# A change to a kernel

A Trainium2 kernel in raw Bass. Each change is traced through the code before it is run; then its result is given, and at the end why.

## The inputs

From the reference program:

~~~python
kernel_name = 'mk_seq_preln_d1_jaxref_r4_172ec9'
_drawn_inputs = setup_inputs
def setup_inputs(seed: int=0):
    np.random.seed(seed)
    _w = jnp.asarray
    def _L0_attn_setup():
        import jax, jax.numpy as jnp
        import numpy as np
        NUM_HEADS = 16
        key = jax.random.key(seed)
        ks = jax.random.split(key, 5)
        B, N, C = (4, 512, 256)
        s = 0.02
        return {'x': jax.random.normal(ks[0], (B, N, C), jnp.float32), 'w_qkv': jax.random.normal(ks[1], (C, 3 * C), jnp.float32) * s, 'b_qkv': jnp.zeros((3 * C,), jnp.float32), 'w_proj': jax.random.normal(ks[2], (C, C), jnp.float32) * s, 'b_proj': jnp.zeros((C,), jnp.float32)}
    _L0_attn_in = _L0_attn_setup()
    def _L0_ffn_setup():
        import jax, jax.numpy as jnp
        import numpy as np
        B, S, H = (4, 512, 256)
        E, K = (8, 2)
        I_R, I_S = (4 * H, 8 * H)
        CAP_FACTOR = 1.25
        SCALE = 1.0
        key = jax.random.key(seed)
        ks = jax.random.split(key, 9)
        std = 0.02
        return {'x': jax.random.normal(ks[0], (B, S, H), jnp.float32), 'router_w': std * jax.random.normal(ks[1], (E, H), jnp.float32), 'rg': std * jax.random.normal(ks[2], (E, H, I_R), jnp.float32), 'ru': std * jax.random.normal(ks[3], (E, H, I_R), jnp.float32), 'rd': std * jax.random.normal(ks[4], (E, I_R, H), jnp.float32), 'sg': std * jax.random.normal(ks[5], (H, I_S), jnp.float32), 'su': std * jax.random.normal(ks[6], (H, I_S), jnp.float32), 'sd': std * jax.random.normal(ks[7], (I_S, H), jnp.float32)}
    _L0_ffn_in = _L0_ffn_setup()
    _d = {'L0_attn_x': _L0_attn_in['x'], 'L0_attn_w_qkv': _L0_attn_in['w_qkv'], 'L0_attn_b_qkv': _L0_attn_in['b_qkv'], 'L0_attn_w_proj': _L0_attn_in['w_proj'], 'L0_attn_b_proj': _L0_attn_in['b_proj'], 'L0_ffn_router_w': _L0_ffn_in['router_w'], 'L0_ffn_rg': _L0_ffn_in['rg'], 'L0_ffn_ru': _L0_ffn_in['ru'], 'L0_ffn_rd': _L0_ffn_in['rd'], 'L0_ffn_sg': _L0_ffn_in['sg'], 'L0_ffn_su': _L0_ffn_in['su'], 'L0_ffn_sd': _L0_ffn_in['sd']}
    _x0 = _d['L0_attn_x']
    _d['L0_attn_x'] = jax.random.normal(jax.random.fold_in(jax.random.key(seed), 1), (8, 512, 256), dtype=_x0.dtype)
    del _x0
    return _d
def setup_inputs(seed=0):
    import zlib
    import numpy as np
    out = dict(_drawn_inputs(seed))
    spreads = {'L0_attn_b_qkv': (0.0, 0.1), 'L0_attn_b_proj': (0.0, 0.1)}
    factors = {'L0_attn_w_qkv': 8.0,
     'L0_ffn_router_w': 3.384,
     'L0_ffn_rg': 3.016,
     'L0_ffn_ru': 2.978,
     'L0_ffn_rd': 2.975}
    for name, (base, spread) in spreads.items():
        noise = np.random.default_rng([zlib.crc32(name.encode()), seed]).standard_normal(out[name].shape)
        drawn = base * np.exp(spread * noise) if base else spread * noise
        out[name] = jnp.asarray(drawn.astype(out[name].dtype))
    for name, factor in factors.items():
        out[name] = (out[name] * factor).astype(out[name].dtype)
    return out
~~~

## The kernel

This version passes the check below. Parts that the changes do not touch are left out, as marked.

~~~python
from contextlib import ExitStack
import concourse.bass as bass
from concourse import mybir
F32 = mybir.dt.float32
F32R = mybir.dt.float32r
BF16 = mybir.dt.bfloat16
U32 = mybir.dt.uint32
ALU = mybir.AluOpType
ACT = mybir.ActivationFunctionType
AX = mybir.AxisListType
P = 128
NB, SEQ, C = 8, 512, 256
NH, HD = 16, 16
CT = C // P
TT = SEQ // P
KT = SEQ // P
GRP = 4
NG = NH // GRP
PAIRS = NH // 2
NE, IR, IS = 8, 4 * C, 8 * C
TOKENS = NB * SEQ
CAP = int(1.25 * TOKENS / NE)
SLOTS = NE * CAP
# ... lines 24 to 34 stand in the diff
PIECE = 3 * CT * IR // PIECES
def piece_parts(n):
    parts, at, end = [], n * PIECE, (n + 1) * PIECE
    while at < end:
        k, off = divmod(at, CT * IR)
        m = min(end - at, CT * IR - off)
        parts.append((k, slice(off, off + m)))
        at += m
    return parts
PARTS_BEFORE = [sum(len(piece_parts(m)) for m in range(n)) for n in range(PIECES + 1)]
PARTS = PARTS_BEFORE[PIECES]
def count(eng, value):
    return max(value, 0) if isinstance(value, int) else eng.to_reg(value)
def counts(eng, *values):
# ... lines 49 to 58 left out
def attention_block(nc, x, w_qkv, b_qkv, w_proj, b_proj, router_w, sg, su, sd,
                    x1_dram, x2t_dram, slots_dram, rows_dram, recip_dram, keep):
    with ExitStack() as ctx:
# ... lines 62 to 68 left out
        before = sb("before", [P, P], BF16)
        ones = sb("ones", [P, P], BF16)
        expert_no = sb("expert_no", [P, TT, NE])
        rank = sb("rank", [P, TT, NE])
# ... lines 73 to 78 left out
        q_st = keep["w_hi"][0][0][:].rearrange("p (h n) -> p h n", n=SEQ), keep["w_hi"][0][1][:].rearrange("p (h n) -> p h n", n=SEQ)
        k_st = keep["w_lo"][0][0][:].rearrange("p (h n) -> p h n", n=SEQ), keep["w_lo"][0][1][:].rearrange("p (h n) -> p h n", n=SEQ)
        qk_hi = keep["w_hi"][0][2][:].rearrange("p (m n) -> p m n", n=SEQ)
        qk_lo = keep["w_lo"][0][2][:].rearrange("p (m n) -> p m n", n=SEQ)
# ... lines 83 to 94 left out
        v_aug = sb("v_aug", [P, KT, NH, 2 * HD])
# ... lines 96 to 100 left out
        den = sb("den", [P, HD])
        rden = sb("rden", [P, HD])
# ... lines 103 to 115 left out
        lg = sb("lg", [P, TT, NE])
        top = sb("top", [P, 2, TT])
        gap = sb("gap", [P, 2, TT])
        best = sb("best", [P, TT])
        key = sb("key", [P, TT, NE])
        chosen = sb("chosen", [P, 2, TT * NE])
        mask = sb("mask", [P, TT * NE], BF16)
# ... lines 123 to 136 left out
        dve_consts = sem("dve_consts")
# ... lines 138 to 194 left out
        logits_read = sem("logits_read")
        choice_steps = sem("choice_steps")
        gap_known = sem("gap_known")
        gap_exp_done = sem("gap_exp_done")
        mask_done = sem("mask_done")
# ... lines 200 to 209 left out
        def _(sp):
            sp.dma_start(xs, xv[0]).then_inc(x_loaded, DMA)
            sp.dma_start(wq_raw, w_qkv.rearrange("(c p) n -> p c n", p=P)).then_inc(wq_loaded, DMA)
            for m in range(4):
                first = (m % 2) * C + (m // 2) * P
                for j in range(2):
                    sp.dma_start(bias_qk[j:P:2, m:m + 1],
                                 b_qkv[first:first + P].rearrange("(r j d a) -> j r d a", j=2, d=HD, a=1)[j]
                                 ).then_inc(bias_loaded, DMA)
            for t in range(2):
                sp.dma_start(bias_v[:, t, :], b_qkv[2 * C:3 * C].partition_broadcast(P)).then_inc(bias_loaded, DMA)
            sp.dma_start(rw_raw[:], router_w).then_inc(rw_loaded, DMA)
            sp.wait_ge(wp_zeroed, 1)
            wpv = w_proj.rearrange("(g j d) n -> j d g n", g=NG, j=GRP)
            for j in range(GRP):
                sp.dma_start(wp[32 * j:32 * j + HD, :, :], wpv[j]).then_inc(wp_loaded, DMA)
            sp.dma_start(wp[HD:HD + 1, 0, :], b_proj.rearrange("(a n) -> a n", a=1)).then_inc(wp_loaded, DMA)
            def load_pair(i, c):
                n, cc = i + c // PAIRS, c % PAIRS
                tile, row, half, ring = cc // 4, 32 * (cc % 4), (c % 4) // 2, 2 * (c % 2)
                tile_split, old_waited, old_used = counts(
                    sp, 4 * n + 2 * (tile + 1), 8 * (PAIRS * i + c) - 15, 8 * (PAIRS * i + c) - 24)
# ... lines 232 to 240 stand in the diff
            def load_max(i, c):
# ... lines 242 to 248 stand in the diff
                sp.wait_ge(o_copied, count(sp, NG * i + g + 1))
                sp.dma_start(den[:], o_sb[HD:P:32, g % 2, :]).then_inc(den_loaded, DMA)
            def store_recip(i, g):
                sp.wait_ge(den_inverted, count(sp, NG * i + g + 1))
                sp.dma_start(recip_dram[g % 2].rearrange("j (a n) -> (j a) n", n=HD), rden[:]).then_inc(recip_stored, DMA)
            def load_recip(i, g):
                stored, used = counts(sp, DMA * (NG * i + g + 1), NG * i + g)
                sp.wait_ge(recip_stored, stored)
                sp.wait_ge(heads_done, used)
                sp.dma_start(r_wide[:], recip_dram[g % 2].rearrange("j (a n) -> j a n", a=1).to_broadcast([GRP, 32, SEQ])
                             ).then_inc(recip_loaded, DMA)
            def store_x1(n):
                sp.wait_ge(x1_done, count(sp, 2 * n + 2))
# ... lines 262 to 273 left out
            def body(i, first, last, more_x):
                for s in range(NH):
                    g, j = s // GRP, s % GRP
                    if s % 2 == 0:
                        if not (last and s // 2 + 3 >= PAIRS):
                            load_pair(i, s // 2 + 3)
                    if j == 0 and (not first or g >= 2):
                        load_den(i, g - 2)
                    if s % 2 == 0 and not (last and s // 2 + 1 >= PAIRS):
                        load_max(i, s // 2 + 1)
                    if not first or g >= 2:
                        if j == 1:
                            store_recip(i, g - 2)
                        if j == 2:
                            load_recip(i, g - 2)
                    if s == 5 and more_x:
# ... lines 290 to 300 stand in the diff
            body(0, True, False, True)
            with sp.Fori(1, NB - 2) as i:
                body(i, False, False, True)
            body(NB - 2, False, False, False)
            body(NB - 1, False, True, False)
            sp.wait_ge(v_copied, NG * NB)
            sp.wait_ge(xt_ready, CT * NB)
            sp.wait_ge(rows_zeroed, DMA * ZERO_STORES)
            for dst, src in zip(keep["raw"][0], (sg.rearrange("(c p) n -> p c n", p=P)[:, :, 0:IR],
                                                 su.rearrange("(c p) n -> p c n", p=P)[:, :, 0:IR],
                                                 sd.rearrange("(f p) n -> p f n", p=P)[:, 0:FT, :])):
                sp.dma_start(dst[:], src).then_inc(keep["raw_loaded"], DMA)
            for g in (2, 3):
# ... lines 314 to 321 left out
        def _(pool):
# ... lines 323 to 329 left out
            pool.iota(rank[:], pattern=[[0, TT], [-1, NE]], base=NE, channel_multiplier=0,
# ... lines 331 to 346 left out
            def rms_of(n):
# ... lines 348 to 350 left out
                pool.tensor_scalar(ms[:], ssq[:], 1.0 / C, RMS_EPS, ALU.mult, ALU.add).then_inc(ms_done, 1)
                pool.wait_ge(ms_done, count(pool, n + 1))
                pool.tensor_tensor(rrms[:], ms[:], minus_half[:], ALU.pow).then_inc(rms_done, 1)
            def normalise_heads(i, g):
# ... lines 355 to 357 left out
                pool.tensor_tensor(heads[:, g % NG, :], o_sb[:, g % 2, :], r_wide[:], ALU.mult).then_inc(heads_done, 1)
# ... lines 359 to 394 left out
        def _(act):
            act.wait_ge(wq_loaded, DMA)
            for c in range(CT):
                for part in range(2):
                    src = wq_raw[:, c, part * C:(part + 1) * C].rearrange("p (r j d) -> p r d j", j=2, d=HD)
                    dst = wq_hi[:, c, part * C:(part + 1) * C].rearrange("p (r d j) -> p r d j", j=2, d=HD)
# ... lines 401 to 405 left out
            def qk_hi_part(n, m):
                ready, left = counts(act, 4 * n + m + 1, 8 * (PAIRS * (n - 1) + 4 * (m // 2) + 3) + 1)
                act.wait_ge(qk_ready, ready)
                act.wait_ge(s_max_ready, left)
                act.activation(qk_hi[:, m, :], m_ps[:], ACT.Identity, bias=bias_qk[:, m:m + 1]).then_inc(qk_hi_done, 1)
            def mt_hi_part(i, c):
                ready, used = counts(act, PAIRS * i + c + 1, 8 * (PAIRS * i + c) - 15)
# ... lines 413 to 434 left out
            def x2t_part(n, c):
                ready, stored, used = counts(act, CT * n + c + 1, DMA * n, n)
                act.wait_ge(x2t_ready, ready)
                act.wait_ge(x2t_stored, stored)
                act.wait_ge(logits_ready, used)
                act.activation(x2t[:, c, :], m_ps[:], ACT.Copy).then_inc(x2t_copied, 1)
            def copy_logits(n):
                act.wait_ge(logits_ready, count(act, n + 1))
                act.activation(lgt[:], m_ps[:, 0:P], ACT.Copy).then_inc(lgt_copied, 1)
            def gap_exp(n):
                act.wait_ge(gap_known, count(act, n + 1))
                act.activation(gap[:, 1, :], gap[:, 0, :], ACT.Exp).then_inc(gap_exp_done, 1)
            def body(i, first, last):
                for s in range(NH):
# ... lines 449 to 455 stand in the diff
                    if s % 2 == 0 and not (last and s == 14):
                        mt_hi_part(i, s // 2 + 1)
                    if not last:
                        if s in XT_SLOTS:
                            xt_hi_part(i + 1, XT_SLOTS.index(s))
# ... lines 461 to 475 stand in the diff
            act.wait_ge(bias_loaded, DMA * 10)
            for m in range(4):
                qk_hi_part(0, m)
            mt_hi_part(0, 0)
            body(0, True, False)
            with act.Fori(1, NB - 1) as i:
                body(i, False, False)
            body(NB - 1, False, True)
            copy_o(NB - 1, 2)
            copy_o(NB - 1, 3)
            act.wait_ge(s_exp_ready, KT * NH * NB)
            act.wait_ge(keep["raw_loaded"], 3 * DMA)
            for n in range(PIECES):
                for k, cols in piece_parts(n):
                    act.activation(keep["w_hi"][0][k][:, cols], flat(keep["raw"][0][k])[:, cols],
                                   ACT.Copy).then_inc(keep["w_hi_done"], 1)
            squares(NB - 1)
            x2t_part(NB - 1, 0)
            x2t_part(NB - 1, 1)
            copy_logits(NB - 1)
            gap_exp(NB - 1)
        @block.vector
        def _(dve):
# ... lines 499 to 506 stand in the diff
                for t in range(TT):
                    dve.bn_stats(st[:, t, :], src[:, t, :]).then_inc(steps, 1)
                made, known = counts(dve, 7, 2 * TT * n + TT)
                dve.wait_ge(dve_consts, made)
                dve.wait_ge(steps, known)
                for t in range(TT):
                    dve.bn_aggr(mv[:, t, :], st[:, t, :]).then_inc(steps, 1)
                dve.wait_ge(steps, count(dve, 2 * TT * n + 2 * TT))
                dve.tensor_scalar(mv[:, :, 1], mv[:, :, 1], LN_EPS, None, ALU.add).then_inc(stats, 1)
            def ln1_a(n):
                dve.wait_ge(x_loaded, count(dve, DMA * (n + 1)))
                ln_stats(n, xs, st1, mv1, ln1_steps, ln1_stats)
            def ln1_b(n):
                dve.wait_ge(ln1_rstd, count(dve, n + 1))
                for t in range(TT):
                    ins = dve.tensor_scalar(xn[:, t, :], xs[:, t, :], mv1[:, t, 0:1], rstd1[:, t:t + 1],
                                            ALU.subtract, ALU.mult)
                ins.then_inc(ln1_done, 1)
            def xt_lo_part(n, c):
                dve.wait_ge(xt_hi_done, count(dve, CT * n + c + 1))
                dve.tensor_tensor(xt_lo[:, c, :], m_ps[:], xt_hi[:, c, :].bitcast(F32),
                                  ALU.subtract).then_inc(xt_split, 1)
            def qk_lo_part(n, m):
                dve.wait_ge(qk_hi_done, count(dve, 4 * n + m + 1))
                dve.scalar_tensor_tensor(out=qk_lo[:, m, :], in0=m_ps[:], scalar=bias_qk[:, m:m + 1],
                                         in1=qk_hi[:, m, :].bitcast(F32), op0=ALU.add,
                                         op1=ALU.subtract).then_inc(qk_split, 1)
            def v_part(n, t):
# ... lines 535 to 537 left out
                dve.tensor_tensor(v_new[:, 2 * t:2 * t + 2, :], m_ps[:].rearrange("p (t c) -> p t c", t=2),
                                  bias_v[:], ALU.add).then_inc(v_biased, 1)
            def v_copy(n, g):
# ... lines 541 to 543 left out
                dve.tensor_copy(v_aug[:, :, GRP * g:GRP * g + GRP, 0:HD],
                                v_new[:, :, 64 * g:64 * g + 64].rearrange("p t (h d) -> p t h d", h=GRP)
                                ).then_inc(v_copied, 1)
            def row_max(i, s, q):
                dve.wait_ge(s_max_ready, count(dve, TT * (NH * i + s) + q + 1))
                dve.tensor_reduce(mx[:, (s // 2) % 2, TT * (s % 2) + q:TT * (s % 2) + q + 1], s_max[q][:],
                                  AX.X, ALU.max).then_inc(max_done, 1)
            def mt_lo_part(i, c):
                dve.wait_ge(mt_hi_done, count(dve, PAIRS * i + c + 1))
                dve.tensor_tensor(mt_lo[:, c % 2, :], m_ps[0:2 * TT, 0:P], mt_hi[:, c % 2, :].bitcast(F32),
                                  ALU.subtract).then_inc(mt_split, 1)
# ... lines 555 to 559 left out
            def add_x(n, t):
# ... lines 561 to 564 left out
                dve.tensor_tensor(part, m_ps[:].rearrange("p (t c) -> p t c", t=2), part, ALU.add).then_inc(x1_done, 1)
            def ln2_a(n):
                dve.wait_ge(x1_done, count(dve, 2 * n + 2))
                ln_stats(n, xr, st2, mv2, ln2_steps, ln2_stats)
            def ln2_b(n):
                ready, sent = counts(dve, n + 1, DMA * 2 * TT * n)
                dve.wait_ge(ln2_rstd, ready)
                dve.wait_ge(rows_sent, sent)
                for t in range(TT):
                    ins = dve.tensor_scalar(xn2[:, t, :], xr[:, t, :], mv2[:, t, 0:1], rstd2[:, t:t + 1],
                                            ALU.subtract, ALU.mult)
                ins.then_inc(ln2_done, 1)
            def over_experts(ap):
                return ap.rearrange("p (t a) -> p t a", a=1).to_broadcast([P, TT, NE])
            def for_both(tensor):
                return tensor[:].rearrange("p (a t) e -> p a (t e)", a=1).to_broadcast([P, 2, TT * NE])
            def by_expert(ap):
                return ap.rearrange("p (t e) -> p t e", e=NE)
            def read_logits(n):
                ready, known = counts(dve, n + 1, n + 1)
                dve.wait_ge(lg_ready, ready)
# ... lines 586 to 612 stand in the diff
                dve.wait_ge(pos_ready, count(dve, n + 1))
                for t in range(TT):
                    dve.tensor_tensor(pos[:, t, :], m_ps[:, NE * t:NE * t + NE], base[:], ALU.add).then_inc(slot_steps, 1)
                    dve.tensor_tensor(base[:], base[:], m_ps[:, NE * (TT + t):NE * (TT + t) + NE],
                                      ALU.add).then_inc(slot_steps, 1)
                    done = done + 2
                    dve.wait_ge(slot_steps, count(dve, done))
                dve.scalar_tensor_tensor(out=slot_all[:], in0=expert_no[:], scalar=float(CAP), in1=pos[:],
                                         op0=ALU.mult, op1=ALU.add).then_inc(pos_read, 1)
            def number(n):
                done = SLOT_STEPS * n + 2 * TT
                dve.wait_ge(pos_read, count(dve, n + 1))
                dve.tensor_tensor(picks[:], chosen[:], for_both(pos), ALU.mult).then_inc(slot_steps, 1)
                dve.wait_ge(slot_steps, count(dve, done + 1))
                dve.tensor_reduce(place[:], picks[:].rearrange("p k (t e) -> p k t e", e=NE), AX.X,
                                  ALU.add).then_inc(slot_steps, 1)
                dve.wait_ge(slot_steps, count(dve, done + 2))
                dve.tensor_tensor(picks[:], chosen[:], for_both(slot_all), ALU.mult).then_inc(slot_steps, 1)
                dve.wait_ge(slot_steps, count(dve, done + 3))
                dve.tensor_reduce(slot[:], picks[:].rearrange("p k (t e) -> p k t e", e=NE), AX.X,
                                  ALU.add).then_inc(slot_steps, 1)
                dve.tensor_scalar(place[:], place[:], float(CAP), None, ALU.is_lt).then_inc(slot_steps, 1)
                dve.wait_ge(slot_steps, count(dve, done + 5))
                dve.scalar_tensor_tensor(out=slot[:], in0=slot[:], scalar=-float(SLOTS), in1=place[:],
                                         op0=ALU.add, op1=ALU.mult).then_inc(slot_steps, 1)
                dve.wait_ge(slot_steps, count(dve, done + 6))
                dve.tensor_scalar(slot[:], slot[:], float(SLOTS), None, ALU.add).then_inc(slot_steps, 1)
                sent, last = counts(dve, DMA * 2 * TT * n, done + 7)
                dve.wait_ge(rows_sent, sent)
                dve.wait_ge(slot_steps, last)
# ... lines 643 to 648 stand in the diff
                dve.reciprocal(share[:, 0, :], total[:]).then_inc(slot_steps, 1)
                dve.wait_ge(slot_steps, count(dve, done + 10))
                dve.tensor_tensor(share[:, 1, :], gap[:, 1, :], share[:, 0, :], ALU.mult).then_inc(slot_steps, 1)
                dve.wait_ge(slot_steps, count(dve, done + 11))
                dve.tensor_tensor(keep["choice_w"][:, bass.ds(n, 1), :, :].rearrange("p n k t -> p (n k) t"),
                                  share[:], place[:], ALU.mult).then_inc(slot_steps, 1)
            SLOT_STEPS = 2 * TT + 12
            def body(i, first, last):
                for s in range(NH):
                    g, j = s // GRP, s % GRP
                    later_max = not (last and s + GRP >= NH)
                    if later_max:
                        row_max(i, s + GRP, 0)
                        row_max(i, s + GRP, 1)
                    if s % 2 == 0 and not (last and s == 14):
                        mt_lo_part(i, s // 2 + 1)
# ... lines 665 to 674 stand in the diff
                    if not first:
                        if s == 1:
                            for gg in range(3):
                                v_copy(i, gg)
                        if s == 5:
# ... lines 680 to 691 stand in the diff
                        if s == 3:
                            ln1_b(i + 1)
                        if s in XT_SLOTS:
                            xt_lo_part(i + 1, XT_SLOTS.index(s))
                        if s in QK_SLOTS:
# ... lines 697 to 704 stand in the diff
                for part in range(2):
                    dve.wait_ge(wq_hi_done, 3 * c + part + 1)
                    src = wq_raw[:, c, part * C:(part + 1) * C].rearrange("p (r j d) -> p r d j", j=2, d=HD)
                    hi = wq_hi[:, c, part * C:(part + 1) * C].rearrange("p (r d j) -> p r d j", j=2, d=HD)
                    lo = wq_lo[:, c, part * C:(part + 1) * C].rearrange("p (r d j) -> p r d j", j=2, d=HD)
                    dve.tensor_tensor(lo, src, hi.bitcast(F32), ALU.subtract).then_inc(wq_lo_done, 1)
                dve.wait_ge(wq_hi_done, 3 * c + 3)
                dve.tensor_tensor(wq_lo[:, c, 2 * C:], wq_raw[:, c, 2 * C:], wq_hi[:, c, 2 * C:].bitcast(F32),
                                  ALU.subtract).then_inc(wq_lo_done, 1)
            dve.wait_ge(rwt_ready, 1)
            dve.tensor_copy(rwt[:, :, 0:NE], m_ps[:, 0:CT * NE].rearrange("p (c e) -> p c e", c=CT)).then_inc(rwt_copied, 1)
            dve.wait_ge(bias_loaded, DMA * 10)
            xt_lo_part(0, 0)
            xt_lo_part(0, 1)
# ... lines 719 to 722 left out
            dve.wait_ge(dve_consts, 7)
# ... lines 724 to 729 left out
                    mt_lo_part(0, 0)
            body(0, True, False)
            with dve.Fori(1, NB - 1) as i:
                body(i, False, False)
            body(NB - 1, False, True)
            invert_den(NB - 1, 2)
            invert_den(NB - 1, 3)
            for n in range(PIECES):
                for m, (k, cols) in enumerate(piece_parts(n)):
                    dve.wait_ge(keep["w_hi_done"], PARTS_BEFORE[n] + m + 1)
                    dve.tensor_tensor(keep["w_lo"][0][k][:, cols], flat(keep["raw"][0][k])[:, cols],
                                      keep["w_hi"][0][k][:, cols].bitcast(F32), ALU.subtract).then_inc(keep["w_split"], 1)
            add_x(NB - 1, 0)
            add_x(NB - 1, 1)
# ... lines 744 to 752 stand in the diff
            def front_xt(n, c):
                ready, emptied = counts(pe, n + 1, bank.value)
                pe.wait_ge(ln1_done, ready)
                pe.wait_ge(bank.sem, emptied)
                for t in range(TT):
                    ins = pe.transpose(m_ps[:, P * t:P * t + P], xn[:, t, P * c:P * c + P], ident[:])
                ins.then_inc(xt_ready, 1)
                bank.is_(xt_split, CT * n + c + 1)
            def front_qk(n, m):
                split, emptied = counts(pe, CT * n + CT, bank.value)
                pe.wait_ge(xt_split, split)
                pe.wait_ge(bank.sem, emptied)
                cols = slice((m % 2) * C + (m // 2) * P, (m % 2) * C + (m // 2) * P + P)
                parts = [(w[:, c, cols], xp[:, c, :]) for c in range(CT)
                         for w, xp in ((wq_hi, xt_hi), (wq_hi, xt_lo), (wq_lo, xt_hi))]
                for k, (w, xp) in enumerate(parts):
                    ins = pe.matmul(m_ps[:], w, xp, start=(k == 0), stop=(k == len(parts) - 1))
                ins.then_inc(qk_ready, 1)
                bank.is_(qk_split, 4 * n + m + 1)
            def front_v(n, h):
                pe.wait_ge(bank.sem, count(pe, bank.value))
                for t in (2 * h, 2 * h + 1):
                    out = m_ps[:, C * (t % 2):C * (t % 2) + C]
                    parts = [(xp[:, c, P * t:P * t + P], w[:, c, 2 * C:]) for c in range(CT)
                             for xp, w in ((xt_hi, wq_hi), (xt_hi, wq_lo), (xt_lo, wq_hi))]
                    for k, (xp, w) in enumerate(parts):
                        ins = pe.matmul(out, xp, w, start=(k == 0), stop=(k == len(parts) - 1))
                ins.then_inc(v_ready, 1)
# ... lines 781 to 787 stand in the diff
                half, ring = (s // 4) % 2, s % 4
                pe.matmul(s_max[q][:], q_st[half][0:ROWS_MAX, ring, P * q:P * q + P],
                          k_st[half][0:ROWS_MAX, ring, :], start=True, stop=True).then_inc(s_max_ready, 1)
            def scores_exp(i, s, k):
                read, loaded = counts(pe, KT * (NH * i + s) + k - 1, 2 * DMA * ((PAIRS // 2) * i + s // 4 + 1))
                if k == 0 and s % 2 == 0:
                    pe.wait_ge(max_loaded[(s // 2) % 2], loaded)
                pe.wait_ge(exp_done, read)
                half, ring = (s // 4) % 2, s % 4
                pe.matmul(s_exp[k % 2][:], k_st[half][0:ROWS_EXP, ring, P * k:P * k + P],
                          q_st[half][0:ROWS_EXP, ring, :], start=True, stop=True).then_inc(s_exp_ready, 1)
            def pv(i, g, k):
                if k == 0:
# ... lines 801 to 809 left out
            def max_t(i, c):
                reduced, emptied = counts(pe, 2 * TT * (PAIRS * i + c + 1), bank.value)
# ... lines 812 to 814 left out
                bank.is_(mt_split, PAIRS * i + c + 1)
# ... lines 816 to 825 left out
            def back_xt(n, c):
                normal, emptied = counts(pe, n + 1, bank.value)
                pe.wait_ge(ln2_done, normal)
                pe.wait_ge(bank.sem, emptied)
                for t in range(TT):
                    ins = pe.transpose(m_ps[:, P * t:P * t + P], xn2[:, t, P * c:P * c + P], ident[:])
                ins.then_inc(x2t_ready, 1)
                bank.is_(x2t_copied, CT * n + c + 1)
# ... lines 834 to 841 left out
                ins.then_inc(logits_ready, 1)
            def logits_t(n):
                pe.wait_ge(lgt_copied, count(pe, n + 1))
                pe.transpose(m_ps[:, 0:P], lgt[:], ident[:]).then_inc(lg_ready, 1)
                bank.is_(logits_read, n + 1)
            def positions(n):
                known, emptied = counts(pe, n + 1, bank.value)
                pe.wait_ge(mask_done, known)
                pe.wait_ge(bank.sem, emptied)
                pe.matmul(m_ps[:, 0:TT * NE], before[:], mask[:], start=True, stop=True)
                pe.matmul(m_ps[:, TT * NE:2 * TT * NE], ones[:], mask[:], start=True, stop=True).then_inc(pos_ready, 1)
                bank.is_(pos_read, n + 1)
            def body(i, first, last):
# ... lines 855 to 865 stand in the diff
                            scores_max(i, s + GRP, q)
                        if q == 2:
                            if s % 2 == 0 and not (last and s == 14):
                                max_t(i, s // 2 + 1)
                            if later_max:
                                scores_max(i, s + GRP, 2)
                            if not (first and s < GRP):
                                pv(i, s // GRP - 1, s % GRP)
                            if not last:
                                if s in XT_SLOTS:
                                    front_xt(i + 1, XT_SLOTS.index(s))
                                if s in QK_SLOTS:
                                    front_qk(i + 1, QK_SLOTS.index(s))
                                if s in V_SLOTS:
                                    front_v(i + 1, V_SLOTS.index(s))
# ... lines 881 to 889 stand in the diff
                        scores_exp(i, s, q)
            pe.wait_ge(consts_made, 9)
            pe.wait_ge(rw_loaded, DMA)
            for c in range(CT):
                ins = pe.transpose(m_ps[:, NE * c:NE * c + NE], rw_raw[:, P * c:P * c + P], ident[0:NE, 0:NE])
            ins.then_inc(rwt_ready, 1)
            bank.is_(rwt_copied, 1)
            front_xt(0, 0)
            front_xt(0, 1)
            pe.wait_ge(wq_lo_done, 3 * CT)
            for m in range(4):
                front_qk(0, m)
            front_v(0, 0)
            front_v(0, 1)
            pe.wait_ge(dve_consts, 7)
# ... lines 905 to 920 left out
            back_xt(NB - 1, 0)
            back_xt(NB - 1, 1)
# ... lines 923 to 942 left out
        tile(None if first else Tile("first", 2 * n - 1), a, b, 0, (), None)
        tile(a, b, Tile("expert", 0) if last else Tile("first", 2 * n + 2), 1, range(PIECES) if last else (), 1)
    def experts(n, first, last):
        before = Tile("first", NB - 1) if first else Tile("expert", 2 * n - 1, 1, 1)
# ... lines 947 to 962 left out
def ffn_block(nc, sg, su, sd, rg, ru, rd, x1_dram, x2t_dram, slots_dram, rows_dram, keep, out):
    assert sum(SPLIT) == CAP and NB % 2 == 0 and NE % 2 == 0
    with ExitStack() as ctx:
# ... lines 966 to 1056 left out
            load_tile(Tile("first", 0))
# ... lines 1058 to 1113 left out
            tile_hi_part(Tile("first", 0), 0)
            all_tiles(act, tile)
        @block.vector
        def _(dve):
            def tile_lo_part(t, parity):
                for c in range(CT):
                    dve.wait_ge(tile_hi, count(dve, CT * t.no + c + 1))
                    src = y_ps[parity][:, SEQ * c:SEQ * c + t.cols] if t.kind == "expert" else xt[:, c, :]
                    dve.tensor_tensor(t_lo[parity][:, c, 0:t.cols], src, t_hi[parity][:, c, 0:t.cols].bitcast(F32),
                                      ALU.subtract).then_inc(tile_split, 1)
            def finish(t, parity):
# ... lines 1125 to 1130 left out
                elif t.kind == "first":
                    dve.wait_ge(x1_loaded, count(dve, DMA * (t.index + 1)))
                    dve.tensor_tensor(ys[parity][:], y, x1[:], ALU.add).then_inc(y_done, 1)
                else:
                    dve.wait_ge(x1_loaded, count(dve, DMA * (NB + t.index + 1)))
                    dve.tensor_tensor(ys[parity][:], y, x1[:], ALU.add).then_inc(y_read, 1)
# ... lines 1137 to 1139 left out
                    for k in range(2):
                        for r in range(TT):
                            ins = dve.scalar_tensor_tensor(out=ys[parity][:, r, :], in0=picked[:, k, r, :],
                                                           scalar=pick_w[:, k, r:r + 1], in1=ys[parity][:, r, :],
                                                           op0=ALU.mult, op1=ALU.add)
# ... lines 1145 to 1150 left out
            def tile(before, t, after, parity, pieces, job):
                per_step = len(pieces) // FT
                for f in range(FT):
                    no = FT * t.no + f
                    dve.wait_ge(silu_done, count(dve, no + 1))
                    dve.tensor_tensor(hid[f % 4][:, 0:t.cols], up[f % 2][:, 0:t.cols], hid[f % 4][:, 0:t.cols],
                                      ALU.mult).then_inc(hid_done, 1)
                    for n in pieces[per_step * f:per_step * (f + 1)]:
                        for m, (k, cols) in enumerate(piece_parts(n)):
                            dve.wait_ge(w_hi_done, count(dve, PARTS * job + PARTS_BEFORE[n] + m + 1))
                            dve.tensor_tensor(w_lo[1 - t.set][k][:, cols], flat(raw[1 - t.set][k])[:, cols],
                                              w_hi[1 - t.set][k][:, cols].bitcast(F32), ALU.subtract).then_inc(w_split, 1)
                    dve.wait_ge(hid_hi, count(dve, no + 1))
                    dve.tensor_tensor(h_lo[f % 4][:, 0:t.cols], hid[f % 4][:, 0:t.cols],
                                      h_hi[f % 4][:, 0:t.cols].bitcast(F32), ALU.subtract).then_inc(hid_split, 1)
# ... lines 1166 to 1169 left out
            tile_lo_part(Tile("first", 0), 0)
# ... lines 1171 to 1225 left out
def program(nc, x, w_qkv, b_qkv, w_proj, b_proj, router_w, rg, ru, rd, sg, su, sd, out):
# ... lines 1227 to 1231 left out
    with ExitStack() as ctx:
# ... lines 1233 to 1242 left out
        for name in ("raw_loaded", "w_hi_done", "w_split"):
            keep[name] = ctx.enter_context(nc.semaphore(name))
# ... lines 1245 to 1263 left out
~~~

## The check

Each version is built for the chip and then run in the instruction-level simulator with its race detector on. The run must end, and the outputs must be finite and agree with the reference within bounds. A version can fail by a data race, a semaphore race, a deadlock, NaN or inf, wrong values, a read of memory that it has not written, or a refusal by the build. The simulator fills memory that was never written with NaN and refuses most reads of bytes that still belong to an earlier tile.

## Change 1, to the kernel above

~~~diff
--- before.py
+++ after.py
@@ -24,11 +24,10 @@
 LN_EPS = 1e-5
 RMS_EPS = 1.1920928955078125e-07
 SCALE = HD ** -0.5
-STACK = 4 * HD
-ROWS_MAX = STACK + 1
-ROWS_EXP = STACK + 3
+ROWS_MAX = 65
+ROWS_EXP = ROWS_MAX + 2
 FT = IR // P
-XT_SLOTS, QK_SLOTS, V_SLOTS, PROJ_SLOTS = (4, 5), (6, 7, 13, 15), (10, 14), (8, 9)
+XT_SLOTS, QK_SLOTS, V_SLOTS, PROJ_SLOTS = (4, 5), (6, 9, 12, 15), (13, 14), (7, 8)
 ZERO_STORES = SLOTS // P // 4 + 1
 DMA = 16
 PIECES = 2 * FT
@@ -232,9 +231,7 @@
                 sp.wait_ge(qk_split, tile_split)
                 sp.wait_ge(s_max_ready, old_waited)
                 sp.wait_ge(s_exp_ready, old_used)
-                for r in range(4):
-                    q_part = (qk_hi, qk_hi, qk_lo, qk_lo)[r]
-                    k_part = (qk_hi, qk_lo, qk_hi, qk_lo)[r]
+                for r, q_part, k_part in ((0, qk_hi, qk_hi), (1, qk_hi, qk_lo), (2, qk_lo, qk_hi)):
                     for to, part, m in ((q_st, q_part, 2 * tile), (k_st, k_part, 2 * tile + 1)):
                         sp.dma_start(to[half][HD * r:HD * r + HD, ring:ring + 2, :].bitcast(F32),
                                      part[row:row + 32, m, :].bitcast(F32)).then_inc(pair_loaded[c % 2], DMA)
@@ -242,7 +239,7 @@
                 half, ring = (c % 4) // 2, 2 * (c % 2)
                 sp.wait_ge(mt_split, count(sp, PAIRS * i + c + 1))
                 for r, part in enumerate((mt_hi, mt_lo)):
-                    row = STACK + 1 + r
+                    row = ROWS_MAX + r
                     sp.dma_start(q_st[half][row:row + 1, ring:ring + 2, :].bitcast(F32),
                                  part[:, c % 2, :].bitcast(F32)).then_inc(max_loaded[c % 2], DMA)
             def load_den(i, g):
@@ -290,11 +287,12 @@
                         load_x(i + 2)
                     if s == 10 and not first:
                         store_x1(i - 1)
-                    if s == 13 and not first:
+                    if s == 12 and not first:
                         store_x2t(i - 1)
                     if s == 14:
                         load_xr(i)
             load_x(1)
+            sp.wait_ge(dve_consts, 7)
             for c in range(3):
                 load_pair(0, c)
             load_max(0, 0)
@@ -449,7 +447,7 @@
                     g = s // GRP
                     if s % GRP == 0 and (not first or g >= 2):
                         copy_o(i, g - 2)
-                    if s == 12 and not first:
+                    if s == 11 and not first:
                         x2t_part(i - 1, 1)
                     exps(i, s, 0)
                     exps(i, s, 1)
@@ -461,15 +459,15 @@
                         if s in QK_SLOTS:
                             qk_hi_part(i + 1, QK_SLOTS.index(s))
                     if not first:
+                        if s == 10:
+                            x2t_part(i - 1, 0)
                         if s == 11:
-                            x2t_part(i - 1, 0)
-                        if s == 12:
                             copy_logits(i - 1)
                         if s == 14:
                             gap_exp(i - 1)
                     exps(i, s, 2)
                     exps(i, s, 3)
-                    if s == 11 and not first:
+                    if s == 10 and not first:
                         squares(i - 1)
             xt_hi_part(0, 0)
             xt_hi_part(0, 1)
@@ -499,8 +497,8 @@
             dve.memset(wp[:], 0.0).then_inc(wp_zeroed, 1)
             dve.memset(rwt[:], 0.0).then_inc(dve_consts, 1)
             for h in range(2):
-                dve.memset(q_st[h][STACK:STACK + 32, :, :].bitcast(F32), 0.0).then_inc(dve_consts, 1)
-                dve.memset(k_st[h][STACK:STACK + 32, :, :].bitcast(F32), -1.0).then_inc(dve_consts, 1)
+                dve.memset(q_st[h][0:96, :, :].bitcast(F32), 0.0).then_inc(dve_consts, 1)
+                dve.memset(k_st[h][0:96, :, :].bitcast(F32), -1.0).then_inc(dve_consts, 1)
             dve.memset(v_aug[:], 1.0).then_inc(dve_consts, 1)
             dve.memset(base[:], 0.0).then_inc(dve_consts, 1)
             def ln_stats(n, src, st, mv, steps, stats):
@@ -586,27 +584,29 @@
                 dve.wait_ge(rms_done, known)
                 dve.tensor_tensor(lg[:], m_ps[:, 0:P].rearrange("p (t e) -> p t e", t=TT)[:, :, 0:NE],
                                   over_experts(rrms[:]), ALU.mult).then_inc(logits_read, 1)
-            def choose(n):
-                dve.wait_ge(logits_read, count(dve, n + 1))
-                for k in range(2):
-                    done = CHOICE_STEPS * n + 6 * k
-                    dve.tensor_reduce(top[:, k, :], lg[:], AX.X, ALU.max).then_inc(choice_steps, 1)
-                    dve.wait_ge(choice_steps, count(dve, done + 1))
-                    dve.tensor_tensor(key[:], lg[:], over_experts(top[:, k, :]), ALU.is_equal).then_inc(choice_steps, 1)
-                    dve.wait_ge(choice_steps, count(dve, done + 2))
-                    dve.tensor_tensor(key[:], key[:], rank[:], ALU.mult).then_inc(choice_steps, 1)
-                    dve.wait_ge(choice_steps, count(dve, done + 3))
-                    dve.tensor_reduce(best[:], key[:], AX.X, ALU.max).then_inc(choice_steps, 1)
-                    dve.wait_ge(choice_steps, count(dve, done + 4))
-                    dve.tensor_tensor(by_expert(chosen[:, k, :]), key[:], over_experts(best[:]),
-                                      ALU.is_equal).then_inc(choice_steps, 1)
-                    dve.wait_ge(choice_steps, count(dve, done + 5))
-                    if k == 0:
-                        dve.scalar_tensor_tensor(out=lg[:], in0=by_expert(chosen[:, 0, :]), scalar=-3.0e38, in1=lg[:],
-                                                 op0=ALU.mult, op1=ALU.add).then_inc(choice_steps, 1)
-                        dve.wait_ge(choice_steps, count(dve, done + 6))
-                dve.tensor_tensor(mask[:], chosen[:, 0, :], chosen[:, 1, :], ALU.add).then_inc(mask_done, 1)
-                dve.tensor_tensor(gap[:, 0, :], top[:, 1, :], top[:, 0, :], ALU.subtract).then_inc(gap_known, 1)
+            def choose(n, k):
+                done = CHOICE_STEPS * n + 6 * k
+                if k == 0:
+                    dve.wait_ge(logits_read, count(dve, n + 1))
+                else:
+                    dve.wait_ge(choice_steps, count(dve, done))
+                dve.tensor_reduce(top[:, k, :], lg[:], AX.X, ALU.max).then_inc(choice_steps, 1)
+                dve.wait_ge(choice_steps, count(dve, done + 1))
+                dve.tensor_tensor(key[:], lg[:], over_experts(top[:, k, :]), ALU.is_equal).then_inc(choice_steps, 1)
+                dve.wait_ge(choice_steps, count(dve, done + 2))
+                dve.tensor_tensor(key[:], key[:], rank[:], ALU.mult).then_inc(choice_steps, 1)
+                dve.wait_ge(choice_steps, count(dve, done + 3))
+                dve.tensor_reduce(best[:], key[:], AX.X, ALU.max).then_inc(choice_steps, 1)
+                dve.wait_ge(choice_steps, count(dve, done + 4))
+                dve.tensor_tensor(by_expert(chosen[:, k, :]), key[:], over_experts(best[:]),
+                                  ALU.is_equal).then_inc(choice_steps, 1)
+                dve.wait_ge(choice_steps, count(dve, done + 5))
+                if k == 0:
+                    dve.scalar_tensor_tensor(out=lg[:], in0=by_expert(chosen[:, 0, :]), scalar=-3.0e38, in1=lg[:],
+                                             op0=ALU.mult, op1=ALU.add).then_inc(choice_steps, 1)
+                else:
+                    dve.tensor_tensor(mask[:], chosen[:, 0, :], chosen[:, 1, :], ALU.add).then_inc(mask_done, 1)
+                    dve.tensor_tensor(gap[:, 0, :], top[:, 1, :], top[:, 0, :], ALU.subtract).then_inc(gap_known, 1)
             CHOICE_STEPS = 11
             def read_positions(n):
                 done = SLOT_STEPS * n
@@ -643,6 +643,8 @@
                 dve.tensor_copy(row_no[:], slot[:]).then_inc(rows_known, 1)
                 dve.tensor_copy(keep["row_no"][:, bass.ds(n, 1), :, :].rearrange("p n k t -> p (n k) t"),
                                 slot[:]).then_inc(slot_steps, 1)
+            def weigh(n):
+                done = SLOT_STEPS * n + 2 * TT
                 dve.wait_ge(gap_exp_done, count(dve, n + 1))
                 dve.tensor_scalar(total[:], gap[:, 1, :], 1.0, None, ALU.add).then_inc(slot_steps, 1)
                 dve.wait_ge(slot_steps, count(dve, done + 9))
@@ -665,10 +667,14 @@
                     if j == 1 and (not first or g >= 2):
                         invert_den(i, g - 2)
                     if not first:
+                        if s == 12:
+                            read_logits(i - 1)
                         if s == 13:
-                            read_logits(i - 1)
+                            choose(i - 1, 1)
+                        if s == 14:
+                            read_positions(i - 1)
                         if s == 15:
-                            read_positions(i - 1)
+                            weigh(i - 1)
                     if later_max:
                         row_max(i, s + GRP, 2)
                         row_max(i, s + GRP, 3)
@@ -680,12 +686,14 @@
                             v_copy(i, 3)
                         if s in PROJ_SLOTS:
                             add_x(i - 1, PROJ_SLOTS.index(s))
+                        if s == 8:
+                            ln2_a(i - 1)
                         if s == 9:
-                            ln2_a(i - 1)
-                        if s == 10:
                             ln2_b(i - 1)
-                        if s == 13:
-                            choose(i - 1)
+                        if s == 12:
+                            choose(i - 1, 0)
+                        if s == 14:
+                            number(i - 1)
                     if not last:
                         if s == 2:
                             ln1_a(i + 1)
@@ -697,8 +705,6 @@
                             qk_lo_part(i + 1, QK_SLOTS.index(s))
                         if s in V_SLOTS:
                             v_part(i + 1, V_SLOTS.index(s))
-                    if s == 15 and not first:
-                        number(i - 1)
             ln1_a(0)
             ln1_b(0)
             for c in range(CT):
@@ -744,9 +750,11 @@
             ln2_a(NB - 1)
             ln2_b(NB - 1)
             read_logits(NB - 1)
-            choose(NB - 1)
+            choose(NB - 1, 0)
+            choose(NB - 1, 1)
             read_positions(NB - 1)
             number(NB - 1)
+            weigh(NB - 1)
         @block.tensor
         def _(pe):
             bank = Reader()
@@ -781,7 +789,7 @@
                 bank.is_(v_biased, 2 * n + h + 1)
             def scores_max(i, s, q):
                 reduced, loaded = counts(pe, TT * (NH * i + s) + q - 3,
-                                         8 * DMA * ((PAIRS // 2) * i + s // 4 + 1))
+                                         6 * DMA * ((PAIRS // 2) * i + s // 4 + 1))
                 if q == 0 and s % 2 == 0:
                     pe.wait_ge(pair_loaded[(s // 2) % 2], loaded)
                 pe.wait_ge(max_done, reduced)
@@ -855,11 +863,11 @@
                 for s in range(NH):
                     later_max = not (last and s + GRP >= NH)
                     if not first:
+                        if s == 11:
+                            back_xt(i - 1, 1)
                         if s == 12:
-                            back_xt(i - 1, 1)
-                        if s == 13:
                             logits_t(i - 1)
-                        if s == 15:
+                        if s == 14:
                             positions(i - 1)
                     for q in range(TT):
                         if q < 2 and later_max:
@@ -881,9 +889,9 @@
                             if not first:
                                 if s in PROJ_SLOTS:
                                     project(i - 1, PROJ_SLOTS.index(s))
+                                if s == 10:
+                                    back_xt(i - 1, 0)
                                 if s == 11:
-                                    back_xt(i - 1, 0)
-                                if s == 12:
                                     logits(i - 1)
                         if q == 3 and later_max:
                             scores_max(i, s + GRP, 3)
~~~

### Trace

**Step 1. Hunks in order.**
- Constants: `STACK` goes, `ROWS_MAX = 65`, `ROWS_EXP = 67`. The QK slots become (6, 9, 12, 15), V (13, 14), PROJ (7, 8).
- `load_pair`: three parts instead of four, into rows 0-47 of `q_st`/`k_st`; six DMAs per pair on `pair_loaded`.
- `load_max`: row `ROWS_MAX + r`.
- SP: `store_x2t` at s=12; new `sp.wait_ge(dve_consts, 7)`.
- ACT: `x2t_part` 0 at s=10, part 1 at s=11, `copy_logits` at s=11, `squares` at s=10.
- DVE memsets: rows 0-95 instead of 64-95.
- `choose` is split over k; `weigh` is split from `number`.
- DVE body: `read_logits` at 12, `choose` at 12 and 13, `read_positions` and `number` at 14, `weigh` at 15, `ln2_a` at 8, `ln2_b` at 9.
- DVE tail matches the splits.
- PE: `scores_max` waits for `6 * DMA * (...)`; `back_xt` at 10 and 11, `logits` at 11, `logits_t` at 12, `positions` at 14. All of these use the single bank `m_ps`.

**Step 2. Stacked rows.** Are rows 48-63 defined, now that no DMA fills them? `dve.memset(q_st[h][0:96...], 0.0)` and the -1.0 memset of `k_st` cover them. Their product is 0, and row 64 gives 0 as before. The max rows are 65 and 66, equal to the old `STACK + 1 + r`, and `ROWS_EXP` = 67 covers both. Dropping lo·lo matches the three-product form already in `front_qk`. Sound.

**Step 3. Memset against DMA.** The memset now overlaps the DMA destinations, rows 0-47. The increments of `dve_consts` are 1 (rwt) + 4 (two halves, two tensors) + 1 (`v_aug`) + 1 (`base`) = 7. SP waits for all 7 before `load_pair(0, c)`. This closes the order. The printed memsets have no wait ahead of them in the visible lines.

**Step 4. `pair_loaded`.** Each pair gives 3 × 2 × 16 = 96. For i=0, s=0 the wait is 6·16·1 = 96 on semaphore 0; for s=4 it is 192, the second pair of that parity. The counts agree.

**Step 5. QK slots against reuse.** `qk_hi_part(n, m)` waits for `8 * (PAIRS * (n - 1) + 4 * (m // 2) + 3) + 1`. For n=i+1, m=2 this is 64i+57, which is `scores_max(i, 14, 0)`, issued by PE at s=10; ACT asks at s=12. For m=1 it is 64i+25, long past at s=9. SP's `load_pair` for c=8 at s=10 wants `qk_split` of m=0 and 1, made by DVE at s=6 and s=9. No fault here in the printed lines. Pool's body is left out, so the place of `rms_of` and the ln2 root relative to `normalise_heads` is not judged.

**Step 6. Order of users of `m_ps` on PE, middle trip.**
- s=8: `max_t(5)`, `project` 1.
- s=9: `front_qk` 1.
- s=10: `max_t(6)`, `back_xt` 0.
- s=11: `back_xt` 1 at the head, `logits` at q=2.
- s=12: `logits_t` at the head, then at q=2 `max_t(i, 7)`, then `front_qk` 2.
- s=13: `front_v` 0.
- s=14: `positions` at the head, `max_t(i, 8)`, `front_v` 1.
- s=15: `front_qk` 3.

Does anything use the bank between `logits` and `logits_t`? No slot falls there, and `logits_t` waits for `lgt_copied`, which ACT makes at s=11. That pair holds. The drainers must follow the same order on DVE, which is tested next.

**Step 7. DVE order at s=10.** `back_xt` 0 follows `max_t(6)` inside the same q=2. DVE runs `mt_lo_part(i, 6)` at s=10, so the bank is released. ACT does `mt_hi_part` and then `x2t_part` 0. The orders agree.

**Step 8. DVE order at s=12, trip i=1.** The printed body is:
`row_max(i, s + GRP, 0)`, `row_max(i, s + GRP, 1)`, then `if s % 2 == 0 and not (last and s == 14): mt_lo_part(i, s // 2 + 1)`, and only after it, in the changed lines, `if s == 12: read_logits(i - 1)`.

So at s=12 DVE reaches `mt_lo_part(1, 7)` before `read_logits(0)`. The question is whether `mt_lo_part(1, 7)` can finish without `read_logits(0)`.
- `mt_lo_part(1, 7)` waits for `mt_hi_done` ≥ 8·1+7+1 = 16.
- The 16th increment comes from ACT's `mt_hi_part(1, 7)`, in its s=12 after `exps` 1. Its `ready` count, `PAIRS * i + c + 1`, is also 16, met by PE's `max_t(1, 7)`.
- PE reaches `max_t(1, 7)` at s=12, q=2, after `logits_t(0)` at the head of s=12. `logits_t` ends with `bank.is_(logits_read, n + 1)`, so the bank is free only when `logits_read` ≥ 1.
- `max_t` forms `reduced, emptied = counts(pe, ..., bank.value)`. Its next three lines are left out, but `emptied` is the count of the bank's last reader, as in every sibling.
- `logits_read` is incremented only in `read_logits`, on DVE, behind `mt_lo_part(1, 7)`.

The cycle is DVE `mt_lo_part(1, 7)` → ACT `mt_hi_part(1, 7)` → PE `max_t(1, 7)` → DVE `read_logits(0)` → behind `mt_lo_part(1, 7)`. The Trainium skill's page on PSUM states that the VectorE queue is strict FIFO, so `read_logits` cannot pass the blocked wait.

**Step 9. Could something break the cycle?** Another increment of `logits_read`? None is printed, and `read_logits` carries the only one for n=0. Could `max_t` come earlier than `logits_t` on PE? No: `logits_t` is before `for q in range(TT)`, and `max_t` is under `if q == 2`. In the former order `logits_t` and `read_logits` stood at s=13, an odd step with no `max_t`. Trip i=0 has `first` true and is unaffected, so the stop comes in trip 1.

**Step 10. The same shape at s=14.** `positions(i - 1)` is at the head of PE's s=14 and sets `bank.is_(pos_read, n + 1)`. `max_t(i, 8)` follows, while DVE has `mt_lo_part(i, 8)` before `read_positions(i - 1)`. This is a second cycle of the same form, reached only if the first were absent.

**Step 11. Remaining places.** `choose(n, 1)` waits for `choice_steps` ≥ 11n+6, the sixth step of k=0; counts per n are 6 + 5 = 11, equal to `CHOICE_STEPS`. `weigh` recomputes `done` and waits for `done + 9`, after the same number of increments as before. `gap_exp` at ACT s=14 precedes `weigh` at s=15. These hold.

**Step 12. Weighing.** The operands, memsets and counts hold. The cycle of step 8 depends only on program order in each queue, so it is met on every schedule, in trip i=1 at s=12, before any output. The one left-out link is the wait inside `max_t`, whose count is computed on the printed line. The forecast is a hang.

Verdict before the run: it deadlocks (chance of passing: 4 in 100).

### Result

The version deadlocked.

~~~text
DeadlockException: Deadlock detected!
simulate(): machine quiescent with 8 timeline(s) still parked — deadlock:
  Core 0: PE waits for DVE, DVE waits for ACT, ACT waits for PE.
  The program has branches, so an instruction said to be still to come may never run.
  Core 0: PE is stuck at I-4618 (Matmult, kernel.py:822): logits_read (Sem164) is 0 and must be >= 1. DVE I-2839 (TensorTensor, kernel.py:585) would add 1, but comes 2 instructions after I-2836, where DVE is stuck; 2 more instructions would add to it.
  Core 0: DVE is stuck at I-2836 (TensorTensor, kernel.py:551): mt_hi_done (Sem135) is 15 and must be >= 16. ACT I-1294 (Activation, kernel.py:413) adds 1 on each pass of its loop, and ACT is stuck in that loop at I-1716; 14 more instructions would add to it.
  Core 0: ACT is stuck at I-1716 (EventSemaphore, just before kernel.py:413): mt_ready (Sem134) is 15 and must be >= 16. PE I-4005 (Matmult, kernel.py:822) adds 1 on each pass of its loop, and PE is stuck in that loop at I-4618; 14 more instructions would add to it.
  Core 0: SP is stuck at I-433 (DMACopy, kernel.py:243): mt_split (Sem136) is 15 and must be >= 16. DVE I-2438 (TensorTensor, kernel.py:551) adds 1 on each pass of its loop, and DVE is stuck in that loop at I-2836; 14 more instructions would add to it.
  Core 0: PL is stuck at I-795 (EventSemaphore, just before kernel.py:356): recip_loaded (Sem146) is 80 and must be >= 96. SP I-286 (DMACopy, kernel.py:2
~~~

## Trying a fix

Step 8 found it: PE wants `logits_read` 1 and has 0; DVE wants `mt_hi_done` 16 and has 15; ACT wants `mt_ready` 16 and has 15. The repair places `read_logits` ahead of `mt_lo_part`, likewise `read_positions` at s=14, where step 10 found the twin.

~~~diff
--- before.py
+++ after.py
@@ -663,4 +663,9 @@
                         row_max(i, s + GRP, 0)
                         row_max(i, s + GRP, 1)
+                    if not first:
+                        if s == 12:
+                            read_logits(i - 1)
+                        if s == 14:
+                            read_positions(i - 1)
                     if s % 2 == 0 and not (last and s == 14):
                         mt_lo_part(i, s // 2 + 1)
@@ -668,10 +673,6 @@
                         invert_den(i, g - 2)
                     if not first:
-                        if s == 12:
-                            read_logits(i - 1)
                         if s == 13:
                             choose(i - 1, 1)
-                        if s == 14:
-                            read_positions(i - 1)
                         if s == 15:
                             weigh(i - 1)
~~~

DVE now drains `m_ps` in the order in which PE fills it at s=12 and s=14, so both cycles open, and no semaphore count changes. `lg_ready` and `pos_ready` need nothing from the later `mt_lo_part`. The risk lies in Pool's left-out body: the places of `rms_of` and of the row stores behind `rows_sent`, now awaited earlier by `ln2_b` and `number`. A hidden second fault there is possible, but a pass is more likely. Chance of passing: 77 in 100.

The patched version passed the check.

The pass confirms that draining `m_ps` on DVE in PE's filling order opens the cycles at s=12 and s=14; no run tested either move alone. The patch cures the fault and keeps every slot of the change, giving up nothing of it. The order it adds is only what the shared bank demands. Pool's left-out body brought no second fault in this check; the patched version was not run on a chip.

## Why change 1 failed

One bank with a single recorded reader has to be drained on DVE in the order in which PE fills it. The rule comes from `bank.value` in the code, and from the strict FIFO queue of VectorE. Before the change, both drains stood at odd steps, where no `max_t` runs. A chip would hang too: these are the program's own semaphore waits, and the Trainium skill's page on debugging hangs lists unsatisfiable waits as a cause.

The trace in hindsight. Step 8 decided it, and the message bears out its three engines and its counts. A side remark is too wide: in step 1, "All of these use the single bank `m_ps`" does not hold for `scores_max`, which writes `s_max[q]`. Recounted: 64i+57 for m=2, 96 per pair on `pair_loaded`, seven `dve_consts` increments and 6 + 5 = 11 choice steps hold.

Step 8 rested on the left-out wait inside `max_t`; the message settles it, showing PE's Matmult waiting for `logits_read`. Step 12 is wrong to call this "The one left-out link": the wait and the increment inside `mt_hi_part`, and the increment of `mt_ready` in `max_t`, are left out too. The message settles these as well, with ACT waiting for `mt_ready`, PE's Matmult adding to it, and ACT's Activation adding to `mt_hi_done`. Step 10's second cycle was never reached in the failing run; the patched version does not have it, since `read_positions` also moves ahead of `mt_lo_part`. The left-out Pool body, noted in step 5, was not judged; the passing run, whose Pool code the repair leaves alone, shows no deadlock there.

To carry over. When work that shares one PSUM bank moves to another loop step, list the bank's fills on PE and its drains on each engine that drains it within that step, and check that the orders agree, above all where a step now holds two users.
